# A change to a kernel

A Trainium2 kernel in Tile for eight cores. Each change is traced through the code before it is run; then its result is given, and at the end why.

## The inputs

From the reference program:

~~~python
kernel_name = 'mk_xattn_ffn_d1_seqx_r4_490dae'
~~~

The reference program's inputs, by name, type and shape, before any split over the cores:

~~~text
x: bfloat16 [2, 1024, 256]
ctx_1024: bfloat16 [2, 77, 256]
L0_xattn_W_attn: bfloat16 [256, 768]
L0_xattn_b_attn: bfloat16 [768]
L0_xattn_W_proj: bfloat16 [256, 256]
L0_xattn_b_proj: bfloat16 [256]
L0_ffn_W_fc: bfloat16 [1024, 256]
L0_ffn_ln_w: bfloat16 [1024]
L0_ffn_ln_b: bfloat16 [1024]
L0_ffn_W_proj: bfloat16 [256, 1024]
~~~

## The kernel

This version passes the check below.

~~~python
from contextlib import ExitStack
from concourse import bass, mybir
BF = mybir.dt.bfloat16
F32 = mybir.dt.float32
I32 = mybir.dt.int32
AL = mybir.AluOpType
AF = mybir.ActivationFunctionType
AX = mybir.AxisListType
EXT = 80
NK = 9
NEG = -1e30
UNITS = [[[0, 1], [2, 3, 4]], [[0, 1], [2, 3], [4, 5], [6, 7, 8]]]
def input_shard_spec():
    return {"x": ("core_a", None, None), "ctx_1024": ("core_a", None, None)}
def kernel(tc, ins, outs):
    nc = tc.nc
    with ExitStack() as es:
        Kern(tc, nc, ins, outs[0], es).run()
class Kern:
    def __init__(self, tc, nc, ins, out, es):
        self.tc, self.nc, self.ins, self.out = tc, nc, ins, out
        self.cp = es.enter_context(tc.sbuf_pool(name="const", bufs=1))
        self.wk = es.enter_context(tc.sbuf_pool(name="work", bufs=3))
        self.pp = es.enter_context(tc.sbuf_pool(name="pt", bufs=4))
        self.ps_s = es.enter_context(tc.psum_pool(name="ps_s", bufs=3))
        self.ps_a = es.enter_context(tc.psum_pool(name="ps_a", bufs=1))
        self.ps_m = es.enter_context(tc.psum_pool(name="ps_m", bufs=1))
    def ct(self, shape, dt, name):
        return self.cp.tile(shape, dt, name=name)
    def pm(self):
        return self.ps_m.tile([128, 512], F32, name="pm")
    def loads(self):
        nc, ins, ct = self.nc, self.ins, self.ct
        x, ctx, b_attn = ins["x"], ins["ctx_1024"], ins["L0_xattn_b_attn"]
        w_proj = ins["L0_xattn_W_proj"]
        self.xt = ct([128, 8, 256], BF, "xt")
        xv = x[0].rearrange("(t p) d -> p t d", p=128)
        def xl(eng, t2):
            eng.dma_start(out=self.xt[:, 2 * t2:2 * t2 + 2, :], in_=xv[:, 2 * t2:2 * t2 + 2, :])
        self.wa = ct([128, 2, 768], BF, "wa")
        self.brow = ct([4, 128], BF, "brow")
        self.ctxs = ct([77, 256], BF, "ctxs")
        self.bvv = ct([128, 3, 256], BF, "bvv")
        self.wTf = ct([128, 2, 1024], BF, "wTf")
        self.wTo = ct([128, 8, 256], BF, "wTo")
        self.wp = ct([128, 4, 256], BF, "wp")
        self.lnr = ct([16, 128], BF, "lnr")
        self.ones_f = ct([1, 2], F32, "ones_f")
        nc.vector.memset(self.ones_f[:], 0.0)
        dmy = ct([1, 2], F32, "dmy")
        nc.scalar.activation(out=dmy[:], in_=self.ones_f[:], func=AF.Exp)
        self.wrm = ct([128, 512], BF, "wrm")
        nc.vector.memset(self.wrm[:], 0.0)
        xl(nc.sync, 0)
        nc.scalar.dma_start(out=self.brow[:], in_=b_attn[0:512].rearrange("(t p) -> t p", p=128))
        xl(nc.sync, 1)
        nc.scalar.dma_start(out=self.ctxs[:], in_=ctx[0])
        nc.sync.dma_start(out=self.wa[:], in_=ins["L0_xattn_W_attn"].rearrange("(k p) c -> p k c", p=128))
        xl(nc.scalar, 2)
        nc.sync.dma_start(out=self.bvv[:], in_=b_attn[512:768].rearrange("(o q c) -> o q c", o=1, q=1).broadcast_to([128, 3, 256]))
        xl(nc.scalar, 3)
        nc.sync.dma_start_transpose(out=self.wTf[:], in_=ins["L0_ffn_W_fc"][:, :])
        nc.sync.dma_start_transpose(out=self.wTo[:], in_=ins["L0_ffn_W_proj"][:, :])
        nc.sync.dma_start(out=self.lnr[0:8, :], in_=ins["L0_ffn_ln_w"].rearrange("(t p) -> t p", p=128))
        nc.sync.dma_start(out=self.lnr[8:16, :], in_=ins["L0_ffn_ln_b"].rearrange("(t p) -> t p", p=128))
        nc.vector.memset(self.wp[:].rearrange("p a b -> p (a b)").bitcast(F32), 0.0)
        wpv = w_proj.rearrange("(g h r) d -> h r g d", g=4, h=4, r=16)
        for h in range(4):
            nc.sync.dma_start(out=self.wp[32 * h:32 * h + 16, :, :], in_=wpv[h])
        nc.sync.dma_start(out=self.wp[16:17, 0, :], in_=ins["L0_xattn_b_proj"].rearrange("(o c) -> o c", o=1))
    def consts(self):
        nc, ct = self.nc, self.ct
        IS = self.IS = ct([128, 160], BF, "IS")
        self.ident = IS[:, 0:128]
        V = self.V = ct([128, NK, 16, 32], BF, "V")
        self.Vi = V[:].rearrange("p k h c -> p (k h c)").bitcast(I32)
        pidx = ct([128, 1], I32, "pidx")
        nc.gpsimd.iota(pidx[:], pattern=[[0, 1]], base=0, channel_multiplier=1)
        nc.gpsimd.memset(IS[:, 0:128], 1.0)
        nc.gpsimd.affine_select(out=IS[:, 0:128], in_=IS[:, 0:128], pattern=[[1, 128]], compare_op=AL.is_equal, fill=0.0, base=0, channel_multiplier=-1)
        xi = ct([128, 212], F32, "xi")
        nc.gpsimd.iota(xi[:].rearrange("p (a b) -> p a b", b=4), pattern=[[1, 53], [0, 4]], base=-21, channel_multiplier=0, allow_small_or_imprecise_dtypes=True)
        ii = ct([128, 2, 32], F32, "ii")
        nc.gpsimd.iota(ii[:], pattern=[[0, 2], [1, 32]], base=0, channel_multiplier=0, allow_small_or_imprecise_dtypes=True)
        self.mhalf = ct([128, 2], F32, "mhalf")
        nc.gpsimd.memset(self.mhalf[:], -0.5)
        rowm = self.rowm = ct([128, 2], F32, "rowm")
        nc.gpsimd.memset(rowm[:], 1.0)
        nc.gpsimd.affine_select(out=rowm[:, 0:1], in_=rowm[:, 0:1], pattern=[[0, 1]], compare_op=AL.is_ge, fill=0.0, base=-80, channel_multiplier=1)
        nc.gpsimd.affine_select(out=rowm[:, 1:2], in_=rowm[:, 1:2], pattern=[[0, 1]], compare_op=AL.is_ge, fill=0.0, base=76, channel_multiplier=-1)
        self.onec0 = ct([128, 1], F32, "onec0")
        nc.gpsimd.tensor_tensor(out=self.onec0[:], in0=rowm[:, 0:1], in1=rowm[:, 1:2], op=AL.add)
        j = self.j = nc.gpsimd.partition_id() % 4
        nc.gpsimd.tensor_copy(out=IS[:, 128:160], in_=IS[:, 0:128].rearrange("p (g u) -> p g u", u=4)[:, :, bass.ds(j, 1)])
        self.xnT = ct([128, 2, 1152], BF, "xnT")
        self.KT = ct([128, 2, 1152], BF, "KT")
        nc.vector.memset(self.xnT[:, :, 0:EXT], 0.0)
        nc.vector.memset(self.xnT[:, :, 1104:1152], 0.0)
        nc.vector.memset(self.KT[:, :, 64:EXT], 0.0)
        nc.vector.memset(self.KT[:, :, 1104:1152], 0.0)
        nc.vector.memset(self.KT[:, :, 592:640], 0.0)
        nc.vector.memset(self.xnT[:, :, 592:640], 0.0)
        self.ones = ct([128, 128], BF, "ones")
        nc.vector.memset(self.ones[:], 1.0)
        c32i = ct([128, 2], I32, "c32i")
        nc.vector.tensor_single_scalar(c32i[:, 0:1], pidx[:], 31, op=AL.bitwise_and)
        nc.vector.tensor_scalar(out=c32i[:, 1:2], in0=pidx[:], scalar1=4, scalar2=1, op0=AL.logical_shift_right, op1=AL.bitwise_and)
        cf = ct([128, 4], F32, "cf")
        nc.vector.tensor_copy(out=cf[:, 1:2], in_=c32i[:, 0:1])
        nc.vector.tensor_copy(out=cf[:, 3:4], in_=c32i[:, 1:2])
        nc.vector.tensor_scalar(out=cf[:, 2:3], in0=cf[:, 3:4], scalar1=-1.0, scalar2=1.0, op0=AL.mult, op1=AL.add)
        self.lext = ct([128, 212], BF, "lext")
        nc.vector.tensor_scalar(out=self.lext[:], in0=xi[:], scalar1=cf[:, 1:2], scalar2=None, op0=AL.is_equal)
        self.LL = ct([128, 208], BF, "LL")
        nc.gpsimd.tensor_copy(out=self.LL[:], in_=self.lext[:, bass.ds(3 - j, 208)])
        self.cc = (cf, xi, ii)
    def consts_b(self):
        nc, ct = self.nc, self.ct
        cf, xi, ii = self.cc
        self.pmk = ct([128, 2, 128], BF, "pmk")
        nc.vector.tensor_copy(out=self.pmk[:], in_=cf[:, 2:4].unsqueeze(2).broadcast_to([128, 2, 128]))
        self.R = ct([128, 2, 32], BF, "R")
        nc.vector.tensor_scalar(out=self.R[:], in0=ii[:], scalar1=cf[:, 1:2], scalar2=NEG, op0=AL.is_le, op1=AL.mult)
    def consts2(self):
        nc, ct = self.nc, self.ct
        nc.gpsimd.memset(self.Vi[:, 0:512], 0x3F803F80)
        nc.gpsimd.tensor_copy(out=self.V[:, 0, :, 16:32], in_=self.onec0[:].unsqueeze(1).broadcast_to([128, 16, 16]))
        nc.gpsimd.memset(self.Vi[:, 512:1536], 0x3F803F80)
    def consts3(self):
        nc = self.nc
        nc.vector.tensor_scalar(out=self.bvv[:, 0, :], in0=self.bvv[:, 0, :], scalar1=self.rowm[:, 0:1], scalar2=None, op0=AL.mult)
    def ln_stats(self, tp):
        nc = self.nc
        st = self.wk.tile([128, 2, 6], F32, name="st")
        mv = self.wk.tile([128, 2, 2], F32, name="mv")
        for q in range(2):
            nc.vector.bn_stats(out=st[:, q, :], in_=self.xt[:, 2 * tp + q, :])
        for q in range(2):
            nc.vector.bn_aggr(out=mv[:, q, :], in_=st[:, q, :])
        ve = self.wk.tile([128, 2], F32, name="ve")
        nc.vector.tensor_scalar_add(ve[:], mv[:, :, 1], 1e-5)
        rs = self.wk.tile([128, 2], F32, name="rs")
        nc.gpsimd.tensor_tensor(out=rs[:], in0=ve[:], in1=self.mhalf[:], op=AL.pow)
        self.lnd[tp] = (mv, rs)
    def slot(self):
        return self.ps_s.tile([128, 2, 512], F32, name="sps")
    def warm(self, n):
        t = self.pm()
        for _ in range(n):
            self.nc.tensor.matmul(t[:], lhsT=self.wrm[:, 0:128], rhs=self.wrm[:], start=True, stop=True)
    def T1(self, t, pt):
        nc = self.nc
        for hf in range(2):
            nc.tensor.matmul(pt[:, 160 * hf:160 * hf + 160], lhsT=self.xn[t // 2][t % 2][:, 128 * hf:128 * hf + 128], rhs=self.IS[:], start=True, stop=True, skip_group_check=True)
        ptv = pt[:, 0:320].rearrange("p (h c) -> p h c", h=2)
        nc.scalar.copy(out=self.xnT[:, :, EXT + 128 * t:EXT + 128 * t + 128], in_=ptv[:, :, 0:128])
        nc.scalar.copy(out=self.xqT[:, :, 32 * t:32 * t + 32], in_=ptv[:, :, 128:160])
    def ln_norm(self, tp, eng=None):
        mv, rs = self.lnd[tp]
        self.xn[tp] = []
        for q in range(2):
            xn = self.wk.tile([128, 256], BF, name="xn%d" % q)
            (eng or self.nc.vector).tensor_scalar(out=xn[:], in0=self.xt[:, 2 * tp + q, :], scalar1=mv[:, q, 0:1], scalar2=rs[:, q:q + 1], op0=AL.subtract, op1=AL.mult)
            self.xn[tp].append(xn)
    def ln_T(self, tp, split):
        nc = self.nc
        pt = self.slot()
        for q in range(2):
            for hf in range(2):
                nc.tensor.matmul(pt[:, q, 160 * hf:160 * hf + 160], lhsT=self.xn[tp][q][:, 128 * hf:128 * hf + 128], rhs=self.IS[:], start=True, stop=True, skip_group_check=True)
        ptv = pt[:, :, 0:320].rearrange("p q (h c) -> p q h c", h=2)
        c0 = EXT + 256 * tp
        xo = self.xnT[:, :, c0:c0 + 256].rearrange("p h (q c) -> p q h c", q=2)
        if split:
            for q in range(2):
                nc.scalar.copy(out=xo[:, q], in_=ptv[:, q, :, 0:128])
        else:
            nc.scalar.copy(out=xo, in_=ptv[:, :, :, 0:128])
        nc.scalar.copy(out=self.xqT[:, :, 64 * tp:64 * tp + 64].rearrange("p h (q c) -> p q h c", q=2), in_=ptv[:, :, :, 128:160])
    def k_proj(self, pk, n, hf, eng="act"):
        nc = self.nc
        for kd in range(2):
            nc.tensor.matmul(pk, lhsT=self.wa[:, kd, 256 + 128 * hf:384 + 128 * hf], rhs=self.xnT[:, kd, EXT + 512 * n:EXT + 512 * n + 512], start=(kd == 0), stop=(kd == 1))
        if eng:
            self.k_ev(pk, n, hf, eng)
    def k_part(self, pk, n, hf, q):
        c0 = EXT + 512 * n + 256 * q
        for kd in range(2):
            self.nc.tensor.matmul(pk[:, 0:256], lhsT=self.wa[:, kd, 256 + 128 * hf:384 + 128 * hf], rhs=self.xnT[:, kd, c0:c0 + 256], start=(kd == 0), stop=(kd == 1))
    def k_pev(self, pk, n, hf, q):
        c0 = EXT + 512 * n + 256 * q
        self.nc.scalar.activation(out=self.KT[:, hf, c0:c0 + 256], in_=pk[:, 0:256], func=AF.Identity, bias=self.bcol[:, 2 + hf:3 + hf])
    def k_ev(self, pk, n, hf, eng):
        nc = self.nc
        o = self.KT[:, hf, EXT + 512 * n:EXT + 512 * n + 512]
        if eng == "act":
            nc.scalar.activation(out=o, in_=pk, func=AF.Identity, bias=self.bcol[:, 2 + hf:3 + hf])
        else:
            nc.vector.tensor_scalar(out=o, in0=pk, scalar1=self.bcol[:, 2 + hf:3 + hf], scalar2=None, op0=AL.add)
    def q_mm(self, pq, n):
        nc = self.nc
        for hf in range(2):
            for kd in range(2):
                nc.tensor.matmul(pq[:, 128 * hf:128 * hf + 128], lhsT=self.wa[:, kd, 128 * hf:128 * hf + 128], rhs=self.xqT[:, kd, 128 * n:128 * n + 128], start=(kd == 0), stop=(kd == 1))
    def q_ev(self, pq, n, hf):
        self.nc.vector.scalar_tensor_tensor(out=self.QT[:, hf, :, 128 * n:128 * n + 128], in0=pq[:, 128 * hf:128 * hf + 128].unsqueeze(1).broadcast_to([128, 2, 128]),
                                            scalar=self.bcol[:, hf:hf + 1], in1=self.pmk[:], op0=AL.add, op1=AL.mult)
    def qk1(self):
        pq = self.pm()
        self.q_mm(pq, 1)
        self.q_ev(pq, 1, 0)
        self.q_ev(pq, 1, 1)
        sl = self.slot()
        self.k_proj(sl[:, 0, :], 1, 0, "dve")
    def k_m(self, n, hf, eng):
        self.k_proj(self.pm()[:], n, hf, eng)
    def v_mm(self, pv, ks):
        nc = self.nc
        for q, k in enumerate(ks):
            o = pv[:, 256 * q:256 * q + 256]
            for kd in range(2):
                nc.tensor.matmul(o, lhsT=self.xnT[:, kd, 128 * k:128 * k + 128], rhs=self.wa[:, kd, 512:768], start=(kd == 0), stop=(kd == 1 and k != 0), skip_group_check=True)
            if k == 0:
                nc.tensor.matmul(o, lhsT=self.IS[0:77, 0:128], rhs=self.ctxs[:], start=False, stop=True, skip_group_check=True)
    def v_ev(self, pv, ks, eng=None):
        n = len(ks)
        b0 = 0 if ks[0] == 0 else 1
        o = self.V[:, ks[0]:ks[0] + n, :, 0:16]
        i = pv[:, 0:256 * n].rearrange("p (t h c) -> p t h c", t=n, h=16)
        bb = self.bvv[:, b0:b0 + n, :].rearrange("p t (h c) -> p t h c", h=16)
        if eng is None:
            self.nc.vector.tensor_tensor(out=o, in0=i, in1=bb, op=AL.add)
        else:
            tmp = self.wk.tile([128, 2, 16, 16], F32, name="vtmp")
            self.nc.scalar.copy(out=tmp[:, 0:n], in_=i)
            self.nc.gpsimd.tensor_tensor(out=o, in0=tmp[:, 0:n], in1=bb, op=AL.add)
    def v_proj(self, ks):
        pv = self.pm()
        self.v_mm(pv, ks)
        self.v_ev(pv, ks)
    def kwin(self, s, k):
        lo, hi = 128 * s, 128 * s + 128
        i0 = 0 if k == 0 else 32 * k - 20
        return max(lo, i0), hi, i0
    def s_unit(self, s, g, ui):
        nc = self.nc
        u = UNITS[s][ui]
        hf = g // 2
        wins = [self.kwin(s, k) for k in u]
        offs, o = [], 0
        for a, b, _ in wins:
            offs.append(o)
            o += 2 * (b - a)
        sps = self.slot()
        for q, k in enumerate(u):
            a, b, i0 = wins[q]
            n = b - a
            ml, mh = max(a, i0), min(b, i0 + 32)
            for pi in range(2):
                r = (2 * g + pi) % 4
                rs_ = slice(32 * r, 32 * r + 32)
                ov = sps[:, pi, offs[q]:offs[q] + 2 * n].rearrange("p (h c) -> p h c", h=2)
                nc.tensor.matmul(ov, lhsT=self.KT[rs_, hf, 128 * k:128 * k + 128], rhs=self.QT[rs_, hf, :, a:b], start=(q == 0), stop=False, skip_group_check=True)
            if mh > ml:
                for pi in range(2):
                    r = (2 * g + pi) % 4
                    rs_ = slice(32 * r, 32 * r + 32)
                    ov = sps[:, pi, offs[q]:offs[q] + 2 * n].rearrange("p (h c) -> p h c", h=2)
                    LLs = self.LL[rs_, 0:128] if k == 0 else self.LL[rs_, 80:208]
                    nc.tensor.matmul(ov[:, :, ml - a:mh - a], lhsT=LLs, rhs=self.R[rs_, :, ml - i0:mh - i0], start=False, stop=False, skip_group_check=True)
        self.su[(s, g, ui)] = (sps, wins, offs, o)
    def exp_unit(self, s, g, ui):
        sps, wins, offs, o = self.su[(s, g, ui)]
        P = self.pp.tile([128, 2, 512], BF, name="P")
        self.nc.scalar.activation(out=P[:, :, 0:o], in_=sps[:, :, 0:o], func=AF.Exp, scale=0.25)
        self.pu[(s, g, ui)] = P
    def pv_unit(self, s, g, ui):
        nc = self.nc
        _, wins, offs, o = self.su[(s, g, ui)]
        P = self.pu[(s, g, ui)]
        u = UNITS[s][ui]
        kl = NK if s else 5
        if ui == 0:
            self.acc[(s, g)] = self.ps_a.tile([128, 512], F32, name="acc")
        acc = self.acc[(s, g)]
        for q, k in enumerate(u):
            a, b, i0 = wins[q]
            n = b - a
            for h in range(4):
                pi, par = h // 2, h % 2
                pv = P[:, pi, offs[q] + par * n:offs[q] + par * n + n]
                nc.tensor.matmul(acc[32 * h:32 * h + 32, a - 128 * s:b - 128 * s], lhsT=self.V[:, k, 4 * g + h, :], rhs=pv, start=(k == 0), stop=(k == kl - 1), skip_group_check=True, tile_position=(0, 32 * h))
    def norm(self, s, g):
        nc = self.nc
        acc = self.acc[(s, g)]
        yq = self.wk.tile([128, 4, 32], F32, name="yq")
        nc.vector.transpose(out=yq[:].rearrange("p b c -> p (b c)"), in_=acc[:, 0:128])
        rec = self.wk.tile([128, 4], F32, name="rec")
        nc.vector.reciprocal(out=rec[:], in_=yq[:, :, 16])
        yn = self.wk.tile([128, 4, 32], BF, name="yn")
        nc.vector.tensor_tensor(out=yn[:], in0=yq[:], in1=rec[:].unsqueeze(2).broadcast_to([128, 4, 32]), op=AL.mult)
        nc.vector.transpose(out=self.yT[:, s, g, :], in_=yn[:].rearrange("p b c -> p (b c)"))
    def wq_abs(self, w, wid):
        wf = w[:].rearrange("p a b -> p (a b)")
        ab = self.ct([128, 2048], BF, "wabs%d" % wid)
        self.nc.vector.tensor_single_scalar(ab[:].bitcast(I32), wf.bitcast(I32), 0x7FFF7FFF, op=AL.bitwise_and)
        return ab
    def wq_gamma(self, ab, wid):
        nc = self.nc
        pg = self.pm()
        for c in range(4):
            nc.tensor.matmul(pg[32 * c:32 * c + 32, :], lhsT=self.ones[:, 0:32], rhs=ab[:, 512 * c:512 * c + 512], start=True, stop=True, tile_position=(0, 32 * c))
        gs = self.ct([128, 1], F32, "gs%d" % wid)
        nc.vector.tensor_reduce(out=gs[:], in_=pg[:], axis=AX.X, op=AL.add)
        return gs
    def wq_thr(self, gs, wid):
        nc = self.nc
        p2 = self.pm()
        nc.tensor.matmul(p2[:, 0:1], lhsT=self.q32[:], rhs=gs[:], start=True, stop=True)
        th = self.ct([128, 2], F32, "th%d" % wid)
        nc.vector.tensor_scalar(out=th[:, 0:1], in0=p2[:, 0:1], scalar1=1.0 / (1024 * 256), scalar2=1e-6, op0=AL.mult, op1=AL.add)
        nc.vector.tensor_single_scalar(th[:, 1:2], th[:, 0:1], -0.5, op=AL.mult)
        nc.vector.tensor_single_scalar(th[:, 0:1], th[:, 0:1], 0.5, op=AL.mult)
        return th
    def wq_tern(self, w, th, wid, out, eng):
        nc = self.nc
        wf = w[:].rearrange("p a b -> p (a b)")
        qa = self.ct([128, 2048], BF, "qa%d" % wid)
        qb = self.ct([128, 2048], BF, "qb%d" % wid)
        nc.vector.tensor_scalar(out=qa[:], in0=wf, scalar1=th[:, 0:1], scalar2=None, op0=AL.is_gt)
        nc.vector.tensor_scalar(out=qb[:], in0=wf, scalar1=th[:, 1:2], scalar2=None, op0=AL.is_lt)
        eng.tensor_tensor(out=out[:].rearrange("p a b -> p (a b)"), in0=qa[:], in1=qb[:], op=AL.subtract)
    def wconst(self):
        nc, ct = self.nc, self.ct
        self.q32 = ct([128, 128], F32, "q32")
        nc.gpsimd.memset(self.q32[:], 1.0 / 32.0)
    def lnw_cols(self):
        nc = self.nc
        pl = self.pm()
        nc.tensor.matmul(pl[:, 0:16], lhsT=self.lnr[:], rhs=self.IS[0:16, 0:16], start=True, stop=True)
        self.lwb = self.ct([128, 16], F32, "lwb")
        nc.vector.tensor_copy(out=self.lwb[:], in_=pl[:, 0:16])
        self.lbr = self.ct([128, 8, 128], BF, "lbr")
        nc.gpsimd.tensor_copy(out=self.lbr[:], in_=self.lwb[:, 8:16].unsqueeze(2).broadcast_to([128, 8, 128]))
    def wpr_scale(self):
        nc = self.nc
        for ht in range(8):
            nc.vector.tensor_scalar(out=self.wpr[:, ht, 0:256], in0=self.wqT[:, ht, :], scalar1=self.lwb[:, ht:ht + 1], scalar2=None, op0=AL.mult)
    def wcol(self, i):
        nc = self.nc
        p = self.pm()
        for ht in range(8):
            l, r = (self.ones[:], self.wpr[:, ht, 0:256]) if i == 0 else (self.lbr[:, ht, :], self.wqT[:, ht, :])
            nc.tensor.matmul(p[:, 0:256], lhsT=l, rhs=r, start=(ht == 0), stop=(ht == 7))
        if i == 0:
            self.cneg = self.ct([128, 256], F32, "cneg")
            nc.vector.tensor_scalar(out=self.cneg[:], in0=p[:, 0:256], scalar1=-1.0, scalar2=None, op0=AL.mult)
        else:
            self.bW = self.ct([128, 256], F32, "bW")
            nc.vector.tensor_copy(out=self.bW[:], in_=p[:, 0:256])
    def post_a(self, s):
        nc = self.nc
        px = self.pm()
        self.px = getattr(self, "px", {})
        self.px[s] = px
        nc.tensor.matmul(px[:, 0:256], lhsT=self.ident, rhs=self.xown[:, s, :], start=True, stop=False, skip_group_check=True)
        for g in range(3):
            nc.tensor.matmul(px[:, 0:256], lhsT=self.yT[:, s, g, :], rhs=self.wp[:, g, :], start=False, stop=False, skip_group_check=True)
    def post_a2(self, s):
        nc = self.nc
        px = self.px[s]
        nc.tensor.matmul(px[:, 0:256], lhsT=self.yT[:, s, 3, :], rhs=self.wp[:, 3, :], start=False, stop=True, skip_group_check=True)
        st = self.wk.tile([128, 6], F32, name="st1")
        nc.vector.bn_stats(out=st[:], in_=px[:, 0:256])
        mv = self.wk.tile([128, 2], F32, name="mv1")
        nc.vector.bn_aggr(out=mv[:], in_=st[:])
        ve = self.wk.tile([128, 1], F32, name="ve1")
        nc.vector.tensor_scalar_add(ve[:], mv[:, 1:2], 1e-5)
        rs = self.wk.tile([128, 1], F32, name="rs1")
        nc.gpsimd.tensor_tensor(out=rs[:], in0=ve[:], in1=self.mhalf[:, 0:1], op=AL.pow)
        self.pa[s] = (mv, rs)
    def post_b(self, s, act):
        nc = self.nc
        px = self.px[s]
        mv, rs = self.pa[s]
        xn = self.wk.tile([128, 256], BF, name="xn1")
        nc.vector.tensor_scalar(out=xn[:], in0=px[:, 0:256], scalar1=mv[:, 0:1], scalar2=rs[:], op0=AL.subtract, op1=AL.mult)
        pt = px
        for hf in range(2):
            nc.tensor.matmul(pt[:, 256 + 128 * hf:384 + 128 * hf], lhsT=xn[:, 128 * hf:128 * hf + 128], rhs=self.ident, start=True, stop=True, skip_group_check=True)
        x2T = self.wk.tile([128, 2, 128], BF, name="x2T")
        (nc.scalar.copy if act else nc.vector.tensor_copy)(out=x2T[:], in_=pt[:, 256:512].rearrange("p (h c) -> p h c", h=2))
        xb = self.ct([128, 256], F32, "xb%d" % s)
        if s == 0:
            nc.vector.tensor_copy(out=xb[:], in_=px[:, 0:256])
        else:
            nc.vector.tensor_tensor(out=xb[:], in0=px[:, 0:256], in1=self.bW[:], op=AL.add)
        self.pb_[s] = (x2T, xb)
    def post_c(self, s):
        nc = self.nc
        x2T, xb = self.pb_[s]
        sl = self.slot()
        ph = [sl[:, 0, :], sl[:, 1, :]]
        for hb in range(2):
            for q in range(4):
                ht = hb * 4 + q
                for kd in range(2):
                    nc.tensor.matmul(ph[hb][:, 128 * q:128 * q + 128], lhsT=self.wqf[:, kd, 128 * ht:128 * ht + 128], rhs=x2T[:, kd, :], start=(kd == 0), stop=(kd == 1))
        self.ph[s] = ph
    def post_d(self, s):
        nc = self.nc
        gT = self.ct([128, 8, 130], BF, "gT%d" % s)
        nc.gpsimd.memset(gT[:, :, 128:130], 1.0)
        for hb in range(2):
            nc.scalar.activation(out=gT[:, 4 * hb:4 * hb + 4, 0:128], in_=self.ph[s][hb].rearrange("p (a b) -> p a b", a=4), func=AF.Gelu)
        self.gT[s] = gT
    def post_e(self, s):
        nc = self.nc
        gT = self.gT[s]
        pg = (self.ps_a.tile([128, 512], F32, name="acc"))[:]
        po = self.slot()[:, 0, :]
        for hb in range(2):
            for ht in range(4 * hb, 4 * hb + 4):
                nc.tensor.matmul(pg[:, 0:129], lhsT=gT[:, ht, 0:128], rhs=gT[:, ht, 0:129], start=(ht == 0), stop=(ht == 7))
            for ht in range(4 * hb, 4 * hb + 4):
                nc.tensor.matmul(po[:, 0:256], lhsT=gT[:, ht, 0:128], rhs=self.wpr[:, ht, 0:256], start=(ht == 0), stop=(ht == 7))
        self.pe_[s] = (po, pg)
    def post_f(self, s, dst):
        nc = self.nc
        po, pg = self.pe_[s]
        xb = self.pb_[s][1]
        mu = self.wk.tile([128, 4], F32, name="mu")
        junk = self.wk.tile([128, 128], F32, name="junk")
        nc.vector.tensor_scalar(out=mu[:, 0:1], in0=pg[:, 128:129], scalar1=1.0 / 1024, scalar2=None, op0=AL.mult)
        nc.vector.tensor_tensor(out=mu[:, 2:3], in0=mu[:, 0:1], in1=mu[:, 0:1], op=AL.mult)
        nc.vector.scalar_tensor_tensor(out=junk[:], in0=pg[:, 0:128], scalar=1.0 / 1024, in1=self.ident, op0=AL.mult, op1=AL.mult, accum_out=mu[:, 1:2])
        nc.vector.tensor_scalar(out=mu[:, 3:4], in0=mu[:, 1:2], scalar1=mu[:, 2:3], scalar2=1e-5, op0=AL.subtract, op1=AL.add)
        rs2 = self.wk.tile([128, 1], F32, name="rs2")
        nc.gpsimd.tensor_tensor(out=rs2[:], in0=mu[:, 3:4], in1=self.mhalf[:, 0:1], op=AL.pow)
        t1 = self.wk.tile([128, 256], F32, name="t1")
        nc.vector.scalar_tensor_tensor(out=t1[:], in0=self.cneg[:], scalar=mu[:, 0:1], in1=po[:, 0:256], op0=AL.mult, op1=AL.add)
        nc.vector.scalar_tensor_tensor(out=dst, in0=t1[:], scalar=rs2[:], in1=xb[:], op0=AL.mult, op1=AL.add)
    def run(self):
        tc, nc, ct = self.tc, self.nc, self.ct
        self.lnd, self.su, self.pu, self.xn = {}, {}, {}, {}
        self.pa, self.pb_, self.ph, self.gT, self.pe_ = {}, {}, {}, {}, {}
        outt = [ct([128, 256], BF, "outt%d" % s) for s in range(2)]
        recv = [ct([128, 8, 256], BF, "recv%d" % s) for s in range(2)]
        self.yT = ct([128, 2, 4, 128], BF, "yT")
        self.xqT = ct([128, 2, 256], BF, "xqT")
        self.QT = ct([128, 2, 2, 256], BF, "QT")
        self.bcol = ct([128, 4], F32, "bcol")
        self.wqf = ct([128, 2, 1024], BF, "wqf")
        self.wqT = ct([128, 8, 256], BF, "wqT")
        self.wpr = ct([128, 8, 256], BF, "wpr")
        self.acc = {}
        self.xown = ct([128, 2, 256], BF, "xown")
        x = self.ins["x"]
        with tc.manual_schedule():
            self.loads()
            self.consts()
            self.warm(11)
            pb = self.ps_a.tile([128, 512], F32, name="acc")
            nc.tensor.matmul(pb[:, 0:4], lhsT=self.brow[:], rhs=self.IS[0:4, 0:4], start=True, stop=True, skip_group_check=True)
            for hf in range(2):
                nc.tensor.matmul(pb[:, 64 + 77 * hf:64 + 77 * hf + 77], lhsT=self.ctxs[:, 128 * hf:128 * hf + 128], rhs=self.IS[0:77, 0:77], start=True, stop=True, skip_group_check=True)
            nc.scalar.copy(out=self.bcol[:], in_=pb[:, 0:4])
            nc.scalar.copy(out=self.KT[:, :, 0:77], in_=pb[:, 64:218].rearrange("p (h c) -> p h c", h=2))
            self.ln_stats(0)
            self.ln_stats(1)
            self.ln_norm(0)
            self.ln_norm(1)
            self.consts_b()
            self.ln_stats(2)
            self.ln_stats(3)
            self.consts2()
            nc.gpsimd.memset(self.Vi[:, 1536:2304], 0x3F803F80)
            self.ln_T(0, True)
            self.ln_T(1, True)
            pq = self.pm()
            ksl = self.slot()
            self.q_mm(pq, 0)
            self.k_part(ksl[:, 0, :], 0, 0, 0)
            self.q_ev(pq, 0, 0)
            self.k_part(ksl[:, 1, :], 0, 0, 1)
            self.k_pev(ksl[:, 0, :], 0, 0, 0)
            vsl = self.slot()
            self.v_mm(vsl[:, 0, :], [0, 1])
            self.s_unit(0, 0, 0)
            self.exp_unit(0, 0, 0)
            self.k_pev(ksl[:, 1, :], 0, 0, 1)
            self.v_mm(vsl[:, 1, :], [2, 3])
            self.ln_norm(2)
            self.q_ev(pq, 0, 1)
            self.consts3()
            self.v_ev(vsl[:, 0, :], [0, 1])
            t4 = self.ps_a.tile([128, 512], F32, name="acc")
            self.T1(4, t4)
            t5 = self.pm()
            self.T1(5, t5)
            kh1 = self.ps_a.tile([128, 512], F32, name="acc")
            self.k_proj(kh1[:], 0, 1, None)
            self.s_unit(0, 0, 1)
            self.k_ev(kh1[:], 0, 1, "act")
            self.exp_unit(0, 0, 1)
            v45 = self.pm()
            self.v_mm(v45, [4, 5])
            self.v_ev(vsl[:, 1, :], [2, 3])
            self.ln_norm(3)
            self.v_ev(v45, [4, 5])
            batches = [[(0, g, 0), (0, g, 1)] for g in range(4)] + [[(1, g, 2 * e), (1, g, 2 * e + 1)] for g in range(4) for e in range(2)]
            fill = {}
            def at(i, f, *a):
                fill.setdefault(i, []).append((f, a))
            def k1():
                sl = self.k1sl = self.slot()
                self.k_proj(sl[:, 0, :], 1, 0, None)
                self.k_proj(sl[:, 1, :], 1, 1, None)
                self.k_ev(sl[:, 0, :], 1, 0, "dve")
            def k1b():
                self.k_ev(self.k1sl[:, 1, :], 1, 1, "act")
            def q1():
                pq = self.pm()
                self.q_mm(pq, 1)
                self.q_ev(pq, 1, 0)
                self.q_ev(pq, 1, 1)
            def v1():
                sl = self.slot()
                self.v_mm(sl[:, 0, :], [6, 7])
                self.v_mm(sl[:, 1, :], [8])
                self.v_ev(sl[:, 0, :], [6, 7])
                self.v_ev(sl[:, 1, :], [8])
            W = {0: self.wTo, 1: self.wTf}
            O = {0: self.wqT, 1: self.wqf}
            ab, gs, th = {}, {}, {}
            def absw(i):
                ab[i] = self.wq_abs(W[i], i)
            def gam(i):
                gs[i] = self.wq_gamma(ab[i], i)
            def thr(i):
                th[i] = self.wq_thr(gs[i], i)
            def tern(i, eng):
                self.wq_tern(W[i], th[i], i, O[i], eng)
            def thr(i):
                th[i] = self.wq_thr(gs[i], i)
            def dummy(k):
                acc = self.acc[self.cur]
                for _ in range(k):
                    nc.tensor.matmul(acc[:, 256:512], lhsT=self.wrm[:, 0:128], rhs=self.wrm[:, 0:256], start=False, stop=False, skip_group_check=True)
            after = {1: [k1b]}
            at(0, self.ln_T, 3, False)
            at(0, absw, 1)
            at(0, self.wconst)
            at(0, lambda: nc.gpsimd.dma_start(out=self.xown[:], in_=x[0].rearrange("(s p u) d -> p s u d", s=2, u=4)[:, :, bass.ds(self.j, 1), :]))
            at(1, q1)
            at(1, k1)
            at(2, v1)
            at(2, gam, 1)
            at(3, thr, 1)
            at(3, tern, 1, nc.gpsimd)
            at(3, absw, 0)
            at(3, dummy, 3)
            at(4, gam, 0)
            at(4, dummy, 4)
            at(5, thr, 0)
            at(5, tern, 0, nc.vector)
            at(5, self.lnw_cols)
            at(5, dummy, 4)
            at(6, self.post_a, 0)
            at(6, self.post_a2, 0)
            at(6, self.wpr_scale)
            at(7, self.post_b, 0, False)
            at(7, self.wcol, 0)
            at(8, self.wcol, 1)
            at(9, self.post_c, 0)
            at(10, dummy, 4)
            n = len(batches)
            for b in range(n):
                if b + 1 < n:
                    self.s_unit(*batches[b + 1][0])
                    self.s_unit(*batches[b + 1][1])
                    self.exp_unit(*batches[b + 1][0])
                if b == n - 1:
                    self.post_a(1)
                for q in range(2):
                    self.pv_unit(*batches[b][q])
                s, g, u = batches[b][1]
                self.cur = (s, g)
                if u == len(UNITS[s]) - 1:
                    self.norm(s, g)
                for f, a in fill.get(b, []):
                    f(*a)
                if b + 1 < n:
                    self.exp_unit(*batches[b + 1][1])
                for f in after.get(b, []):
                    f()
            outv = self.out.rearrange("b (s p u) d -> s b p u d", s=2, u=4)
            def store(s):
                for b in range(2):
                    eng = nc.sync if b == 0 else nc.scalar
                    eng.dma_start(out=outv[s, b], in_=recv[s][:, 4 * b:4 * b + 4, :])
            self.post_d(0)
            self.post_e(0)
            self.post_a2(1)
            self.post_b(1, True)
            nc.vector.tensor_tensor(out=self.pb_[0][1][:], in0=self.pb_[0][1][:], in1=self.bW[:], op=AL.add)
            self.post_f(0, outt[0][:])
            with tc.collective(replica_groups=[list(range(8))], shared_outs=[recv[0][:], recv[1][:]], sems=2) as cc:
                i0 = cc.remote_dma_broadcast_einops(recv[0][:], outt[0][:], remote_sem=cc.sems[0], repeat="R p f -> S p R f")
                self.post_c(1)
                self.post_d(1)
                self.post_e(1)
                self.post_f(1, outt[1][:])
                i1 = cc.remote_dma_broadcast_einops(recv[1][:], outt[1][:], remote_sem=cc.sems[1], repeat="R p f -> S p R f")
                cc.wait_inc(cc.sems[0], i0, acquire=[recv[0][:]])
                store(0)
                cc.wait_inc(cc.sems[1], i1, acquire=[recv[1][:]])
                store(1)
~~~

## The check

Each version is built for the chip and then run in the instruction-level simulator with its race detector on. The run must end, and the outputs must be finite and agree with the reference within bounds. A version can fail by a data race, a semaphore race, a deadlock, NaN or inf, wrong values, a read of memory that it has not written, or a refusal by the build. The simulator fills memory that was never written with NaN and refuses most reads of bytes that still belong to an earlier tile. Tile gives a tile its slot at its first write; tiles of one tag take their slots in the order in which the code first writes them, while other ready work may be reordered; a deadlock over slots is found when the kernel is built.

## Change 1, to the kernel above

~~~diff
--- before.py
+++ after.py
@@ -308,19 +308,23 @@
     def wq_gamma(self, ab, wid):
         nc = self.nc
         pg = self.pm()
-        for c in range(4):
-            nc.tensor.matmul(pg[32 * c:32 * c + 32, :], lhsT=self.ones[:, 0:32], rhs=ab[:, 512 * c:512 * c + 512], start=True, stop=True, tile_position=(0, 32 * c))
+        for c in range(16):
+            nc.tensor.matmul(pg[:, 0:1], lhsT=ab[:, 128 * c:128 * c + 128], rhs=self.ones[:, 0:1], start=(c == 0), stop=(c == 15))
+        if wid == 0:
+            nc.tensor.matmul(pg[:, 16:32], lhsT=self.lnr[:], rhs=self.IS[0:16, 0:16], start=True, stop=True, skip_group_check=True)
         gs = self.ct([128, 1], F32, "gs%d" % wid)
-        nc.vector.tensor_reduce(out=gs[:], in_=pg[:], axis=AX.X, op=AL.add)
+        nc.vector.tensor_copy(out=gs[:], in_=pg[:, 0:1])
+        if wid == 0:
+            self.lwb = self.ct([128, 16], F32, "lwb")
+            nc.vector.tensor_copy(out=self.lwb[:], in_=pg[:, 16:32])
         return gs
     def wq_thr(self, gs, wid):
         nc = self.nc
         p2 = self.pm()
-        nc.tensor.matmul(p2[:, 0:1], lhsT=self.q32[:], rhs=gs[:], start=True, stop=True)
+        nc.tensor.matmul(p2[:, 0:1], lhsT=self.q1f[:], rhs=gs[:], start=True, stop=True)
         th = self.ct([128, 2], F32, "th%d" % wid)
-        nc.vector.tensor_scalar(out=th[:, 0:1], in0=p2[:, 0:1], scalar1=1.0 / (1024 * 256), scalar2=1e-6, op0=AL.mult, op1=AL.add)
-        nc.vector.tensor_single_scalar(th[:, 1:2], th[:, 0:1], -0.5, op=AL.mult)
-        nc.vector.tensor_single_scalar(th[:, 0:1], th[:, 0:1], 0.5, op=AL.mult)
+        nc.vector.tensor_scalar(out=th[:, 0:1], in0=p2[:, 0:1], scalar1=0.5 / (1024 * 256), scalar2=0.5e-6, op0=AL.mult, op1=AL.add)
+        nc.vector.tensor_single_scalar(th[:, 1:2], th[:, 0:1], -1.0, op=AL.mult)
         return th
     def wq_tern(self, w, th, wid, out, eng):
         nc = self.nc
@@ -332,14 +336,10 @@
         eng.tensor_tensor(out=out[:].rearrange("p a b -> p (a b)"), in0=qa[:], in1=qb[:], op=AL.subtract)
     def wconst(self):
         nc, ct = self.nc, self.ct
-        self.q32 = ct([128, 128], F32, "q32")
-        nc.gpsimd.memset(self.q32[:], 1.0 / 32.0)
+        self.q1f = ct([128, 128], F32, "q1f")
+        nc.gpsimd.memset(self.q1f[:], 1.0)
     def lnw_cols(self):
         nc = self.nc
-        pl = self.pm()
-        nc.tensor.matmul(pl[:, 0:16], lhsT=self.lnr[:], rhs=self.IS[0:16, 0:16], start=True, stop=True)
-        self.lwb = self.ct([128, 16], F32, "lwb")
-        nc.vector.tensor_copy(out=self.lwb[:], in_=pl[:, 0:16])
         self.lbr = self.ct([128, 8, 128], BF, "lbr")
         nc.gpsimd.tensor_copy(out=self.lbr[:], in_=self.lwb[:, 8:16].unsqueeze(2).broadcast_to([128, 8, 128]))
     def wpr_scale(self):
@@ -379,12 +379,16 @@
         rs = self.wk.tile([128, 1], F32, name="rs1")
         nc.gpsimd.tensor_tensor(out=rs[:], in0=ve[:], in1=self.mhalf[:, 0:1], op=AL.pow)
         self.pa[s] = (mv, rs)
-    def post_b(self, s, act):
+    def post_bx(self, s):
         nc = self.nc
         px = self.px[s]
         mv, rs = self.pa[s]
-        xn = self.wk.tile([128, 256], BF, name="xn1")
+        xn = self.xn1[s] = self.wk.tile([128, 256], BF, name="xn1")
         nc.vector.tensor_scalar(out=xn[:], in0=px[:, 0:256], scalar1=mv[:, 0:1], scalar2=rs[:], op0=AL.subtract, op1=AL.mult)
+    def post_b(self, s, act):
+        nc = self.nc
+        px = self.px[s]
+        xn = self.xn1[s]
         pt = px
         for hf in range(2):
             nc.tensor.matmul(pt[:, 256 + 128 * hf:384 + 128 * hf], lhsT=xn[:, 128 * hf:128 * hf + 128], rhs=self.ident, start=True, stop=True, skip_group_check=True)
@@ -443,7 +447,7 @@
     def run(self):
         tc, nc, ct = self.tc, self.nc, self.ct
         self.lnd, self.su, self.pu, self.xn = {}, {}, {}, {}
-        self.pa, self.pb_, self.ph, self.gT, self.pe_ = {}, {}, {}, {}, {}
+        self.pa, self.pb_, self.ph, self.gT, self.pe_, self.xn1 = {}, {}, {}, {}, {}, {}
         outt = [ct([128, 256], BF, "outt%d" % s) for s in range(2)]
         recv = [ct([128, 8, 256], BF, "recv%d" % s) for s in range(2)]
         self.yT = ct([128, 2, 4, 128], BF, "yT")
@@ -543,37 +547,36 @@
                 self.wq_tern(W[i], th[i], i, O[i], eng)
             def thr(i):
                 th[i] = self.wq_thr(gs[i], i)
+            after = {1: [k1b]}
             def dummy(k):
-                acc = self.acc[self.cur]
+                t = self.pm()
                 for _ in range(k):
-                    nc.tensor.matmul(acc[:, 256:512], lhsT=self.wrm[:, 0:128], rhs=self.wrm[:, 0:256], start=False, stop=False, skip_group_check=True)
-            after = {1: [k1b]}
+                    nc.tensor.matmul(t[:], lhsT=self.wrm[:, 0:128], rhs=self.wrm[:], start=True, stop=True)
             at(0, self.ln_T, 3, False)
+            at(0, self.wconst)
             at(0, absw, 1)
-            at(0, self.wconst)
+            at(2, absw, 0)
             at(0, lambda: nc.gpsimd.dma_start(out=self.xown[:], in_=x[0].rearrange("(s p u) d -> p s u d", s=2, u=4)[:, :, bass.ds(self.j, 1), :]))
             at(1, q1)
             at(1, k1)
             at(2, v1)
             at(2, gam, 1)
+            at(3, dummy, 2)
             at(3, thr, 1)
             at(3, tern, 1, nc.gpsimd)
-            at(3, absw, 0)
-            at(3, dummy, 3)
+            at(4, dummy, 2)
             at(4, gam, 0)
-            at(4, dummy, 4)
+            at(5, dummy, 2)
             at(5, thr, 0)
             at(5, tern, 0, nc.vector)
-            at(5, self.lnw_cols)
-            at(5, dummy, 4)
             at(6, self.post_a, 0)
             at(6, self.post_a2, 0)
-            at(6, self.wpr_scale)
-            at(7, self.post_b, 0, False)
-            at(7, self.wcol, 0)
-            at(8, self.wcol, 1)
-            at(9, self.post_c, 0)
-            at(10, dummy, 4)
+            at(7, self.lnw_cols)
+            at(7, self.wpr_scale)
+            at(7, self.post_bx, 0)
+            at(8, self.post_b, 0, False)
+            at(9, self.wcol, 0)
+            at(10, self.wcol, 1)
             n = len(batches)
             for b in range(n):
                 if b + 1 < n:
@@ -584,6 +587,8 @@
                     self.post_a(1)
                 for q in range(2):
                     self.pv_unit(*batches[b][q])
+                if b == n - 1:
+                    self.post_c(0)
                 s, g, u = batches[b][1]
                 self.cur = (s, g)
                 if u == len(UNITS[s]) - 1:
@@ -602,6 +607,7 @@
             self.post_d(0)
             self.post_e(0)
             self.post_a2(1)
+            self.post_bx(1)
             self.post_b(1, True)
             nc.vector.tensor_tensor(out=self.pb_[0][1][:], in0=self.pb_[0][1][:], in1=self.bW[:], op=AL.add)
             self.post_f(0, outt[0][:])
~~~

### Trace

1. The diff, in order:
 - `wq_gamma`: 16 accumulating matmuls into `pg[:, 0:1]` (tag `pm`, one bank). For `wid == 0` there is also a matmul into `pg[:, 16:32]`, and `lwb` is copied out there. `gs` becomes a copy of one column.
 - `wq_thr`: the operand becomes `q1f`, and the 0.5 is folded into the constants.
 - `wconst`: `q32` becomes `q1f`, filled with 1.0.
 - `lnw_cols`: loses its `pm` tile and keeps `lbr`.
 - `post_b`: split into `post_bx` (writes `xn1[s]`) and `post_b`.
 - `run`: adds the dict `self.xn1`.
 - `dummy`: moves from `acc[:, 256:512]` to a fresh `pm` tile.
 - Fill table: `absw 0` goes from 3 to 2, `lnw_cols` from 5 to 7, `wpr_scale` from 6 to 7, `post_b` from 7 to 8, the `wcol`s to 9 and 10, and `post_c(0)` to b = 11. `dummy` at 10 goes away. `post_bx(1)` is added before `post_b(1, True)`.

2. Gamma arithmetic. `lhsT=ab[:, 128c:128c+128]` is [128,128] and `rhs=self.ones[:, 0:1]` is [128,1], so the output is [128,1], matching `pg[:, 0:1]`. Row m after c = 0..15 holds the sum over k and c of `ab[k, 128c+m]`. The slices run 0:128, then 896:1024 at c = 7, up to 1920:2048, which covers all 2048 columns once. `q1f` of 1.0 then sums the 128 rows, so each row of `p2` is the full total T. The old form gave four blocks replicated over 32 rows, reduced and weighted 1/32, which is also T. The scales agree.

3. Threshold. Old: 0.5·(T/262144 + 1e-6), and its -0.5 multiple. New: T·0.5/262144 + 0.5e-6, and -1.0 times it. These are equal up to rounding. `th[:, 1:2]` is now computed from the final `th[:, 0:1]`, which is already halved, so -1.0 is the right factor. Accumulation is fp32 in PSUM; only the summation order changes.

4. Does the second `start=True` in the `pg` bank spoil the sum? The Trainium skill's PSUM page says `first_mm` clears bits over the bank and not data. Column 0's group has ended at c = 15, matmuls complete in program order, and no later matmul accumulates into column 0. `pg[:, 0:1]` therefore keeps its value until `tensor_copy` reads it. No other group shares this bank, since `pm` has one slot and `gam(0)` holds it.

5. Are the operands of the `lnr` matmul there? `lnr[0:8]` and `lnr[8:16]` are both written by sync DMAs in `loads`, `IS[0:16, 0:16]` by `consts`. K = 16, M = 128, N = 16 gives [128,16], which matches 16:32. Tile derives the waits from these accesses. The vector engine copies PSUM to `lwb`, and GpSimd reads only SBUF `lwb` in `lnw_cols`.

6. Is each new or moved name written before its reader?
 - `lwb`: `gam(0)` at b = 4, read at b = 7.
 - `wqT`: `tern 0` at 5, read by `wpr_scale` at 7.
 - `wpr`: written at 7, read by `wcol(0)` at 9.
 - `lbr`: written at 7, read by `wcol(1)` at 10.
 - `bW`: written at 10, read in `post_b(1, True)` after the loop and in the add to `pb_[0][1]`.
 - `cneg`: written at 9, read in `post_f`.
 - `q1f`: written at 0, used at 3.
 - `ab[0]`: `absw 0` at 2, read at 4; its source `wTo` comes from a DMA issued in `loads`.
 - `wqf`: `tern 1` at 3, read by `post_c(0)` at 11.
 All are in order.

7. `pm` has `bufs=1`; could the new tiles deadlock around `px`? The order is: q1 (1), gam 1 (2), dummy and thr 1 (3), dummy and gam 0 (4), dummy and thr 0 (5), `px[0]` (6). `px[0]` lives through `post_bx` at 7 and `post_b` at 8. At b = 7, `lnw_cols` no longer calls `self.pm()`, `wpr_scale` has none and `post_bx` has none. Nothing claims `pm` between 6 and the `xb` copy at 8. Then come `wcol 0` (9), `wcol 1` (10) and `px[1]` (b = 11). After that only `px[1]` is used: `post_d(0)` and `post_e(0)` use `ps_s` and `ps_a`. Each earlier tile's last reader is issued before the next tile's first write.

8. A dummy tile has no reader. Its release depends on its own matmuls, which `start=True` makes independent of earlier contents; `t[:]` is 512 fp32 and fits one bank. Removing the matmuls from `acc` takes away no input of `norm`, which reads `acc[:, 0:128]` only, and k = 0 opens each accumulation.

9. `post_c(0)` at b = 11 takes a `ps_s` slot, of three. Units 11.0 and 11.1 are emitted at b = 10, so the new slot replaces unit 10.1's. Its exp is issued at the end of b = 9. `post_e(0)` next reuses 11.0's slot, whose exp is issued at b = 10 before its pv work. `post_d(0)` follows and reads `ph[0]`. `post_c(1)` is later and finds the older exps and the gelu of `ph[0]` already issued. No cycle appears.

10. PE order at b = 11: `post_a(1)` needs `yT[:, 1, 0..2]`, and the norm of g = 2 is issued at b = 9. It also needs `pm` freed by the `bW` copy issued at 10. `post_c(0)` reads `x2T`, written at b = 8; tag `x2T` has three buffers and the second tile comes only in `post_b(1)`. `norm(1,3)` is issued after `post_c(0)` but waits only on pv matmuls.

11. Is tag `xn1` a clash? `ln_norm` also uses the name `xn1` for q = 1, giving four tiles, then two from `post_bx`, over three buffers. The fifth tile, at b = 7, replaces tp = 1's, last read in `ln_T(1)`; the sixth replaces tp = 2's, last read by `T1(5)`. `post_b` reads `self.xn1[s]` before any third reuse. For s = 1, `post_bx(1)` comes after `post_a2(1)` sets `pa[1]`.

12. Vector stalls: `absw 0` at b = 2 now precedes `v_ev` and may wait for the `wTo` transpose. That DMA sits on the sync queue, and the sync work printed ahead of it waits on nothing the vector engine does at b = 2, so this costs time only. Space: `q1f` replaces `q32` at the same size and `lwb` keeps its size.

13. Weighing: no fault was found. The riskiest new access is the `pg[:, 16:32]` matmul sharing a bank with the finished sum; the `stop=(c == 15)` group before it closes that, because clearing bits leaves data. The next riskiest is `px[0]` held over batch 7 in the single `pm` slot, closed by `lnw_cols` no longer taking a tile. The forecast is that it passes.

Verdict before the run: it passes the check (chance of passing: 90 in 100).

### Result

The version passed the check.

## Why change 1 passed

A near version deadlocked:

~~~text
concourse.bass_interp.DeadlockException: Deadlock detected!
Tile pm_860 (needed by I-861, InstMatmult from kernel.py::339) is waiting for a slot of tag 'pm' (without tag= or offset=, a tile's tag is its name) of pool 'ps_m' (bufs=1); all of that tag's slots are held by pm_805.
If the tiles on a line above must be live at the same time, raise bufs= for their tag or give some of them another tag.
Core 0, ins I-863, InstTensorCopy from kernel.py::341 deadlocked waiting for instruction I-861, InstMatmult from kernel.py::339 to complete in instruction I-863
[cut]
~~~

From that version to this one:

~~~diff
--- before.py
+++ after.py
@@ -311,6 +311,11 @@
         for c in range(16):
             nc.tensor.matmul(pg[:, 0:1], lhsT=ab[:, 128 * c:128 * c + 128], rhs=self.ones[:, 0:1], start=(c == 0), stop=(c == 15))
+        if wid == 0:
+            nc.tensor.matmul(pg[:, 16:32], lhsT=self.lnr[:], rhs=self.IS[0:16, 0:16], start=True, stop=True, skip_group_check=True)
         gs = self.ct([128, 1], F32, "gs%d" % wid)
         nc.vector.tensor_copy(out=gs[:], in_=pg[:, 0:1])
+        if wid == 0:
+            self.lwb = self.ct([128, 16], F32, "lwb")
+            nc.vector.tensor_copy(out=self.lwb[:], in_=pg[:, 16:32])
         return gs
     def wq_thr(self, gs, wid):
@@ -336,8 +341,4 @@
     def lnw_cols(self):
         nc = self.nc
-        pl = self.pm()
-        nc.tensor.matmul(pl[:, 0:16], lhsT=self.lnr[:], rhs=self.IS[0:16, 0:16], start=True, stop=True)
-        self.lwb = self.ct([128, 16], F32, "lwb")
-        nc.vector.tensor_copy(out=self.lwb[:], in_=pl[:, 0:16])
         self.lbr = self.ct([128, 8, 128], BF, "lbr")
         nc.gpsimd.tensor_copy(out=self.lbr[:], in_=self.lwb[:, 8:16].unsqueeze(2).broadcast_to([128, 8, 128]))
@@ -574,5 +575,4 @@
             at(7, self.wpr_scale)
             at(7, self.post_bx, 0)
-            at(8, dummy, 1)
             at(8, self.post_b, 0, False)
             at(9, self.wcol, 0)
~~~

The change is weakest at `ps_m`, which has `bufs=1`. `post_a(0)` writes `px[0]` in batch 6. The new split lets `post_bx` read it in batch 7, while `post_b` still transposes into it and copies from it in batch 8. Until that `xb` copy, no other `pm` tile may be first written.

In the near version `lnw_cols`, in batch 7, began with `pl = self.pm()`. The message fits this. I-861, an InstMatmult at kernel.py::339, is the `pl[:, 0:16]` matmul, and I-863, at 341, is the `lwb` copy. The holder pm_805 is `px[0]`: `post_a(0)` makes the last `pm` tile before `lnw_cols`, and the tag has one slot. Its slot frees only after `post_b`, whose matmuls come later on the same tensor queue, behind I-861.

The passing version makes `lwb` in `pg[:, 16:32]` in batch 4, inside the tile that `gam(0)` already holds, so `lnw_cols` takes no tile. Removing `at(8, dummy, 1)` closes a second claim ahead of `post_b`; that claim alone was not run. In the kernel before the change, `lnw_cols` ran in batch 5, before `px[0]` existed.

The rule is from the message (all slots of the tag held) and the code. Sharing the bank keeps the finished column 0 because, by the PSUM page, `first_mm` clears bits, not data.

On a chip. No chip run of this version is shown, and a pass in the simulator leaves that open.

The trace in hindsight. Step 7 decided it: it named `px[0]` as live from batch 6 to the `xb` copy in batch 8 and listed every `pm` claim around it, which is exactly what broke in the near version. One clause of step 9 is out of order: the code issues `post_d(0)` before `post_e(0)`, not after it; the slot count there does not depend on it and stands. Step 4 closed the shared bank by the right rule, and the pass agrees in the simulator. The pass also settles step 9's slot order and step 11's reuse of `xn1` as free of deadlock. No step rested on left-out lines.

To carry over. When a consumer of a tile in a one-buffer pool is moved to a later batch, list every call between the tile's first write and its last read that takes a tile of the same tag, helpers and dummy matmuls included.
